# A change to a kernel

A Trainium2 kernel in Tile for eight cores. Each change is traced through the code before it is run; then its result is given, and at the end why.

## The inputs

From the reference program:

~~~python
kernel_name = 'mk_prb_d1_jaxref_r8_6e9a6e'
~~~

The reference program's inputs, by name, type and shape, before any split over the cores:

~~~text
L0_attn_x: bfloat16 [16, 256, 256]
L0_attn_wq: bfloat16 [256, 256]
L0_attn_wk: bfloat16 [256, 256]
L0_attn_wv: bfloat16 [256, 256]
L0_attn_wo: bfloat16 [256, 256]
L0_attn_fq1_w: bfloat16 [16, 16]
L0_attn_fq1_b: bfloat16 [16]
L0_attn_fq2_w: bfloat16 [16, 16]
L0_attn_fq2_b: bfloat16 [16]
L0_attn_fk1_w: bfloat16 [16, 16]
L0_attn_fk1_b: bfloat16 [16]
L0_attn_fk2_w: bfloat16 [16, 16]
L0_attn_fk2_b: bfloat16 [16]
L0_attn_norm_w: bfloat16 [16]
L0_ffn_router_w: bfloat16 [8, 256]
L0_ffn_gate_w: bfloat16 [8, 512, 256]
L0_ffn_up_w: bfloat16 [8, 512, 256]
L0_ffn_down_w: bfloat16 [8, 256, 512]
~~~

## The kernel

This version passes the check below.

~~~python
from contextlib import ExitStack
from concourse import mybir
BF = mybir.dt.bfloat16
F32 = mybir.dt.float32
ALU = mybir.AluOpType
ACTF = mybir.ActivationFunctionType
AX = mybir.AxisListType
ENG = mybir.EngineType
ALL = ("core_a", "core_b", "hbm")
GROUPS = [list(range(8))]
CAP = 128
def input_shard_spec():
    return {
        "L0_attn_x": (ALL, None, None),
        "L0_ffn_gate_w": (ALL, None, None),
        "L0_ffn_up_w": (ALL, None, None),
        "L0_ffn_down_w": (ALL, None, None),
    }
def kernel(tc, ins, outs):
    nc = tc.nc
    V, S, G, T = nc.vector, nc.scalar, nc.gpsimd, nc.tensor
    x, out = ins["L0_attn_x"], outs[0]
    with tc.sbuf_pool(name="cst", bufs=1) as cp, tc.sbuf_pool(name="rot", bufs=2) as rp, tc.psum_pool(
        name="ps", bufs=4
    ) as pp, ExitStack() as es:
        order = es.enter_context(ExitStack())
        order.enter_context(tc.manual_schedule(engines={ENG.PE, ENG.DVE, ENG.Activation, ENG.Pool}))
        def mm(shape, dt=F32):
            return pp.tile(shape, dt, name="mm", tag="mm", bufs=7)
        def sb(name, shape, dt=BF):
            return cp.tile(shape, dt, name=name)
        gw = sb("gw", [128, 4, 256])
        uw = sb("uw", [128, 4, 256])
        dw = sb("dw", [128, 2, 512])
        xs = sb("xs", [128, 4, 256])
        wn = sb("wn", [128, 4, 2, 256])
        fw = sb("fw", [16, 4, 16])
        fb = sb("fb", [16, 5])
        rw = sb("rw", [8, 256])
        nc.sync.dma_start(
            out=xs[:].rearrange("p (b s) d -> p b s d", b=2), in_=x[:, :, :].rearrange("b (s p) d -> p b s d", p=128)
        )
        S.dma_start(out=uw[:], in_=ins["L0_ffn_up_w"][0].rearrange("(a p) h -> p a h", p=128))
        nc.sync.dma_start(out=gw[:], in_=ins["L0_ffn_gate_w"][0].rearrange("(a p) h -> p a h", p=128))
        nc.sync.dma_start(out=rw[:], in_=ins["L0_ffn_router_w"][:, :])
        for i, n in enumerate(["fq1", "fq2", "fk1", "fk2"]):
            nc.sync.dma_start(out=fw[:, i, :], in_=ins[f"L0_attn_{n}_w"][:, :])
        for i, n in ((2, "wv"), (1, "wk"), (0, "wq"), (3, "wo")):
            (nc.sync if i == 3 else S).dma_start(
                out=wn[:, i], in_=ins[f"L0_attn_{n}"][:, :].rearrange("(a p) d -> p a d", p=128)
            )
        ones = sb("ones", [128, 128])
        ident = sb("ident", [128, 128])
        rep = sb("rep", [16, 128])
        bd = sb("bd", [128, 128])
        bdq = sb("bdq", [128, 128])
        cmask = sb("cmask", [128, 64])
        upper = sb("upper", [128, 128])
        em4 = sb("em4", [128, 4], F32)
        emask = sb("emask", [128, 2], F32)
        lmask = sb("lmask", [128, 8, 8], F32)
        mhalf = sb("mhalf", [128, 32], F32)
        slot = sb("slot", [128, CAP])
        V.memset(ones[:], 1.0)
        V.memset(mhalf[:], -0.5)
        V.memset(em4[:], 1.0)
        V.memset(lmask[:], 1.0)
        def asel(o, i, pat, op, base, cm):
            G.affine_select(out=o, in_=i, pattern=pat, compare_op=op, fill=0.0, base=base, channel_multiplier=cm)
        asel(ident[:], ones[:], [[1, 128]], ALU.is_equal, 0, -1)
        G.dma_start(out=dw[:], in_=ins["L0_ffn_down_w"][0].rearrange("(a p) h -> p a h", p=128))
        asel(rep[:], ones[0:16, :], [[0, 8], [1, 16]], ALU.is_equal, 0, -1)
        asel(bd[:], ones[:], [[-16, 8], [0, 16]], ALU.is_ge, 0, 1)
        asel(bd[:], bd[:], [[16, 8], [0, 16]], ALU.is_ge, 15, -1)
        asel(lmask[:], lmask[:], [[1, 8], [-1, 8]], ALU.is_gt, 0, 0)
        asel(upper[:], ones[:], [[1, 128]], ALU.is_gt, 0, -1)
        G.iota(slot[:], pattern=[[1, CAP]], base=1, channel_multiplier=0, allow_small_or_imprecise_dtypes=True)
        asel(em4[:], em4[:], [[-32, 4]], ALU.is_ge, 0, 1)
        asel(em4[:], em4[:], [[32, 4]], ALU.is_ge, 15, -1)
        G.dma_start(out=fb[:, 0:1], in_=ins["L0_attn_fq1_b"][:].unsqueeze(1))
        def late_constants():
            for i, n in enumerate(["fq2_b", "fk1_b", "fk2_b", "norm_w"]):
                G.dma_start(out=fb[:, i + 1 : i + 2], in_=ins[f"L0_attn_{n}"][:].unsqueeze(1))
            for a in range(2):
                asel(cmask[a * 64 : a * 64 + 64, :], ones[a * 64 : a * 64 + 64, 0:64], [[1, 64]], ALU.is_ge, 0, -1)
        gum = sb("gum", [128, 4, 512])
        dm = sb("dm", [128, 4, 256])
        gua = sb("gua", [128, 8, 4, 512])
        da = sb("da", [128, 8, 4, 256])
        osb = sb("osb", [128, 4, 256])
        oall = [sb(f"oall{b}", [128, 8, 512]) for b in range(4)]
        most = sb("most", [16, 1], F32)
        mosts = sb("mosts", [16, 8, 1], F32)
        def busy(n):
            ps = mm([128, 128])
            for _ in range(n):
                T.matmul(ps[:], lhsT=ones[:], rhs=ones[:], start=True, stop=True)
        st = sb("st", [128, 4, 6], F32)
        mv = sb("mv", [128, 4, 2], F32)
        rs = sb("rs", [128, 4], F32)
        nm = sb("nm", [128, 4], F32)
        nr = sb("nr", [128, 4], F32)
        xn = sb("xn", [128, 4, 256])
        xT = sb("xT", [128, 2, 512])
        xnT = sb("xnT", [128, 2, 512])
        rwT = sb("rwT", [128, 2, 8])
        sw = sb("sw", [128, 8], F32)
        lg = sb("lg", [128, 4, 8], F32)
        pr = sb("pr", [128, 4, 8], F32)
        wk = sb("wk", [128, 4, 8], F32)
        wkb = sb("wkb", [128, 4, 8])
        keep = sb("keep", [128, 4, 8])
        slots = sb("slots", [128, 4, 8])
        mx = sb("mx", [128, 4], F32)
        sm = sb("sm", [128, 4], F32)
        gt = sb("gt", [128, 4, 8, 8], F32)
        eq = sb("eq", [128, 4, 8, 8], F32)
        def transposed(dst, src, eng):
            for k in range(2):
                ps = mm([128, 512], BF)
                for t in range(4):
                    T.transpose(ps[:, t * 128 : t * 128 + 128], src[:, t, k * 128 : k * 128 + 128], ident[:])
                eng[k](dst[:, k, :], ps[:])
        busy(22)
        for t in range(4):
            V.bn_stats(st[:, t, :], xs[:, t, :])
        for t in range(4):
            V.bn_aggr(mv[:, t, :], st[:, t, :])
        V.tensor_scalar_add(rs[:], mv[:, :, 1], 1e-5)
        G.tensor_tensor(out=rs[:], in0=rs[:], in1=mhalf[:, 0:4], op=ALU.pow)
        V.tensor_scalar_mul(nm[:], mv[:, :, 0], -1.0)
        transposed(xT, xs, (S.copy, V.tensor_copy))
        for w, src in enumerate((gw, uw)):
            for k in range(2):
                ps = mm([128, 512], BF)
                for a in range(4):
                    T.transpose(ps[:, a * 128 : a * 128 + 128], src[:, a, k * 128 : k * 128 + 128], ident[:])
                (V.tensor_copy if k else S.copy)(gum[:, w * 2 + k, :], ps[:])
        for c in range(2):
            ps = mm([128, 2, 256], BF)
            for a in range(2):
                for k in range(2):
                    T.transpose(
                        ps[:, a, k * 128 : k * 128 + 128],
                        dw[:, k, (2 * c + a) * 128 : (2 * c + a) * 128 + 128],
                        ident[:],
                    )
            (V.tensor_copy if c else S.copy)(dm[:, 2 * c : 2 * c + 2, :], ps[:])
        late_constants()
        cc = es.enter_context(
            tc.collective(
                replica_groups=GROUPS, shared_outs=[gua[:], da[:], mosts[:]] + [o[:] for o in oall], sems=7
            )
        )
        def gather(dst, src, sem):
            i = cc.remote_dma_broadcast_einops(dst, src, remote_sem=sem, repeat="R p f -> S p R f")
            cc.wait_inc(sem, i, acquire=[dst])
        gather(gua[:].rearrange("p r a f -> p r (a f)"), gum[:].rearrange("p a f -> p (a f)"), cc.sems[0])
        gather(da[:].rearrange("p r a f -> p r (a f)"), dm[:].rearrange("p a f -> p (a f)"), cc.sems[1])
        vb = sb("vb", [128, 4, 16, 2, 16])
        G.memset(vb[:], 0.0)
        ps = mm([128, 2, 8], BF)
        for k in range(2):
            T.transpose(ps[:, k, :], rw[:, k * 128 : k * 128 + 128], ident[0:8, 0:8])
        V.tensor_copy(rwT[:], ps[:])
        busy(6)
        psw = mm([128, 8])
        for k in range(2):
            T.matmul(psw[:], lhsT=ones[:], rhs=rwT[:, k], start=k == 0, stop=k == 1)
        psl = mm([128, 4, 8])
        for t in range(4):
            for k in range(2):
                T.matmul(psl[:, t], lhsT=xT[:, k, t * 128 : t * 128 + 128], rhs=rwT[:, k], start=k == 0, stop=k == 1)
        V.tensor_copy(sw[:], psw[:])
        def wide(a):
            return a.unsqueeze(2).broadcast_to([128, 4, 8])
        def center():
            for t in range(4):
                V.scalar_tensor_tensor(lg[:, t], sw[:], nm[:, t : t + 1], psl[:, t], op0=ALU.mult, op1=ALU.add)
        def choose(b):
            ts = slice(2 * b, 2 * b + 2)
            p, g, q = pr[:, ts], gt[:, ts], eq[:, ts]
            pj = p.unsqueeze(2).broadcast_to([128, 2, 8, 8])
            pe = p.unsqueeze(3).broadcast_to([128, 2, 8, 8])
            lm = lmask[:].unsqueeze(1).broadcast_to([128, 2, 8, 8])
            return [
                lambda: V.tensor_tensor(out=q, in0=pj, in1=pe, op=ALU.is_equal),
                lambda: V.tensor_tensor(out=g, in0=pj, in1=pe, op=ALU.is_gt),
                lambda: V.tensor_tensor(out=q, in0=q, in1=lm, op=ALU.mult),
                lambda: V.tensor_tensor(out=g, in0=g, in1=q, op=ALU.add),
                lambda: V.tensor_tensor(out=g, in0=g, in1=pj, op=ALU.mult),
                lambda: V.tensor_reduce(out=wk[:, ts], in_=g, axis=AX.X, op=ALU.add),
                lambda: V.tensor_single_scalar(keep[:, ts], wk[:, ts], 0.9, op=ALU.is_le),
                lambda: enlist(b),
                lambda: V.tensor_tensor(out=wkb[:, ts], in0=keep[:, ts], in1=p, op=ALU.mult),
            ]
        def enlist(b):
            ps = mm([128, 2, 8])
            for t in range(2):
                T.matmul(ps[:, t], lhsT=upper[:], rhs=keep[:, 2 * b + t], start=True, stop=t == 0)
            T.matmul(ps[:, 1], lhsT=ones[:], rhs=keep[:, 2 * b], start=False, stop=True)
            ts = slice(2 * b, 2 * b + 2)
            V.scalar_tensor_tensor(slots[:, ts], ps[:], 1.0, keep[:, ts], op0=ALU.add, op1=ALU.mult)
        chain = iter(
            [
                center,
                lambda: V.tensor_tensor(out=lg[:], in0=lg[:], in1=wide(rs[:]), op=ALU.mult),
                lambda: V.tensor_reduce(out=mx[:], in_=lg[:], axis=AX.X, op=ALU.max),
                lambda: V.tensor_tensor(out=lg[:], in0=lg[:], in1=wide(mx[:]), op=ALU.subtract),
                lambda: S.activation(pr[:], lg[:], ACTF.Exp),
                lambda: V.tensor_reduce(out=sm[:], in_=pr[:], axis=AX.X, op=ALU.add),
                lambda: V.reciprocal(sm[:], sm[:]),
                lambda: V.tensor_tensor(out=pr[:], in0=pr[:], in1=wide(sm[:]), op=ALU.mult),
                *choose(0),
                *choose(1),
            ]
        )
        def router(n):
            for _ in range(n):
                next(chain)()
        frep = sb("frep", [16, 4, 8, 16])
        fbd = sb("fbd", [128, 4, 128])
        bias = sb("bias", [128, 5], F32)
        wt = sb("wt", [128, 5, 2, 256])
        wot = sb("wot", [128, 2, 256])
        q = sb("q", [128, 2, 512])
        kk = sb("kk", [128, 2, 512])
        qeo = sb("qeo", [128, 2, 2, 512])
        kt = sb("kt", [128, 4, 256])
        def fold(i):
            wi, f = ((0, 0), (0, 1), (1, 2), (1, 3), (2, None))[i]
            ps = mm([128, 2, 256])
            for k in range(2):
                for g in range(2):
                    T.matmul(
                        ps[:, k, g * 128 : g * 128 + 128],
                        lhsT=wn[:, wi, g, k * 128 : k * 128 + 128],
                        rhs=ident[:] if f is None else fbd[:, f],
                        start=True,
                        stop=True,
                    )
            S.copy(wt[:, i], ps[:])
        def project(dst, b, g):
            pa, pb = mm([128, 512]), mm([128, 512])
            for pt, i in ((pa, b), (pb, b + 1)):
                for k in range(2):
                    T.matmul(
                        pt[:],
                        lhsT=wt[:, i, k, g * 128 : g * 128 + 128],
                        rhs=xnT[:, k, :],
                        start=k == 0,
                        stop=k == 1,
                    )
            t1 = rp.tile([128, 512], BF, name="t1")
            S.activation(t1[:], pa[:], ACTF.Identity, bias=bias[:, b : b + 1])
            V.scalar_tensor_tensor(dst[:, g], pb[:], bias[:, b + 1 : b + 2], t1[:], op0=ALU.add, op1=ALU.mult)
        def values(t):
            ps = mm([128, 16, 16])
            for k in range(2):
                T.matmul(ps[:], lhsT=xnT[:, k, t * 128 : t * 128 + 128], rhs=wt[:, 4, k], start=k == 0, stop=k == 1)
            S.copy(vb[0:64, t, :, 0, :], ps[0:64])
            S.copy(vb[64:128, t, :, 1, :], ps[64:128])
        over = sb("over", [1, 1], mybir.dt.int32)
        def longest():
            ps = mm([16, 2, 8])
            for t in range(4):
                T.matmul(ps[:, t // 2], lhsT=ones[:, 0:16], rhs=keep[:, t], start=t % 2 == 0, stop=t % 2 == 1)
            V.tensor_reduce(out=most[:], in_=ps[:], axis=AX.XY, op=ALU.max)
            gather(mosts[:], most[:], cc.sems[6])
        def overflow():
            V.tensor_reduce(out=over[:], in_=mosts[0:1], axis=AX.XY, op=ALU.max)
        hot = sb("hot", [128, 4, 8, CAP])
        spread = sb("spread", [CAP, 4, 8, 128])
        xe = sb("xe", [128, 2, 8, 2, CAP])
        ws = sb("ws", [CAP, 2, 8], F32)
        def mark(ids, t):
            V.tensor_tensor(
                out=hot[:, t],
                in0=ids[:].unsqueeze(1).broadcast_to([128, 8, CAP]),
                in1=slots[:, t].unsqueeze(2).broadcast_to([128, 8, CAP]),
                op=ALU.is_equal,
            )
        def route_x(b, e):
            ps = mm([128, 2, 2, CAP])
            for d in range(2):
                for k in range(2):
                    for t in range(2):
                        T.matmul(
                            ps[:, d, k],
                            lhsT=xn[:, 2 * b + t, k * 128 : k * 128 + 128],
                            rhs=hot[:, 2 * b + t, e + d],
                            start=t == 0,
                            stop=t == 1,
                        )
            (V.tensor_copy if e % 4 == 2 else S.copy)(xe[:, b, e : e + 2], ps[:])
        def route_y(b):
            ps = mm([CAP, 8])
            for e in range(8):
                for t in range(2):
                    T.matmul(
                        ps[:, e : e + 1],
                        lhsT=hot[:, 2 * b + t, e],
                        rhs=wkb[:, 2 * b + t, e : e + 1],
                        start=t == 0,
                        stop=t == 1,
                    )
            V.tensor_copy(ws[:, b], ps[:])
            for t in range(2 * b, 2 * b + 2):
                ps = mm([CAP, 8, 128], BF)
                for e in range(8):
                    T.transpose(ps[:, e], hot[:, t, e], ident[:])
                (V.tensor_copy if t % 2 else S.copy)(spread[:, t], ps[:])
        oT = sb("oT", [128, 2, 512])
        kvs = sb("kvs", [128, 2, 2, 3, 128])
        sT = sb("sT", [128, 2, 4, 2, 2, 2, 64])
        def states(b):
            for g in range(2):
                ps = mm([128, 3, 8, 16])
                for j in range(3):
                    for i in range(j + 1):
                        t, a = 2 * b + i // 2, i % 2
                        T.matmul(
                            ps[:, j],
                            lhsT=kt[:, t, g * 128 : g * 128 + 128],
                            rhs=vb[:, t, g * 8 : g * 8 + 8, a, :],
                            start=i == 0,
                            stop=i == j,
                        )
                V.tensor_tensor(
                    out=kvs[:, b, g],
                    in0=ps[:].rearrange("p j h e -> p j (h e)"),
                    in1=bd[:].unsqueeze(1).broadcast_to([128, 3, 128]),
                    op=ALU.mult,
                )
        def scores(b, half):
            pss = {r: mm([128, 2, 2, 2, 64]) for r in (2 * half, 2 * half + 1)}
            for tt in range(2):
                for g in range(2):
                    for a in range(2):
                        c0 = (2 * b + tt) * 128 + a * 64
                        for r in pss:
                            T.matmul(
                                pss[r][a * 64 : a * 64 + 64, tt, g],
                                lhsT=kk[r * 32 : r * 32 + 32, g, c0 : c0 + 64],
                                rhs=qeo[r * 32 : r * 32 + 32, g, :, c0 : c0 + 64],
                                start=True,
                                stop=True,
                            )
            for r in pss:
                V.tensor_tensor(
                    out=sT[:, b, r].rearrange("p a b c f -> p (a b c) f"),
                    in0=pss[r][:].rearrange("p a b c f -> p (a b c) f"),
                    in1=cmask[:].unsqueeze(1).broadcast_to([128, 8, 64]),
                    op=ALU.mult,
                )
        def heads(b):
            po = mm([128, 2, 16, 16])
            for tt in range(2):
                rows = po[tt * 64 : tt * 64 + 64]
                t = 2 * b + tt
                first = True
                for a in range(2):
                    j = 2 * tt + a
                    if j == 0:
                        continue
                    for g in range(2):
                        c0 = t * 128 + a * 64
                        T.matmul(
                            rows[:, a, g * 8 : g * 8 + 8],
                            lhsT=q[:, g, c0 : c0 + 64],
                            rhs=kvs[:, b, g, j - 1],
                            start=first,
                            stop=False,
                            skip_group_check=True,
                        )
                        first = False
                for h in range(16):
                    p, par = h // 2, h % 2
                    T.matmul(
                        rows[:, :, h, :],
                        lhsT=sT[:, b, p % 4, tt, p // 4, par, :],
                        rhs=vb[:, t, h],
                        start=False,
                        stop=h == 15,
                        skip_group_check=True,
                    )
            sq = rp.tile([128, 32, 16], F32, name="sq")
            ob = rp.tile([128, 32, 16], F32, name="ob")
            ms = rp.tile([128, 32], F32, name="ms")
            on = rp.tile([128, 2, 256], BF, name="on")
            pv = po[:].rearrange("p a h e -> p (a h) e")
            S.activation(sq[:], pv, ACTF.Square, scale=0.25)
            S.copy(ob[:], pv)
            V.tensor_reduce(out=ms[:], in_=sq[:], axis=AX.X, op=ALU.add)
            V.tensor_scalar_add(ms[:], ms[:], 1e-5)
            G.tensor_tensor(out=ms[:], in0=ms[:], in1=mhalf[:], op=ALU.pow)
            G.tensor_tensor(
                out=on[:].rearrange("p a (h e) -> p (a h) e", e=16),
                in0=ob[:],
                in1=ms[:].unsqueeze(2).broadcast_to([128, 32, 16]),
                op=ALU.mult,
            )
            return on
        def turn(b, on):
            ps = mm([128, 2, 2, 128], BF)
            for k in range(2):
                for a in range(2):
                    T.transpose(ps[:, k, a], on[:, a, k * 128 : k * 128 + 128], ident[:])
            for k in range(2):
                dst = oT[:, k, b * 256 : b * 256 + 256].rearrange("p (t a c) -> p a t c", t=2, a=2)
                V.tensor_copy(dst, ps[:, k].rearrange("p a (t c) -> p a t c", t=2))
        def hidden(b, e):
            pg, pu = mm([128, 4, CAP]), mm([128, 4, CAP])
            for pt, o in ((pg, 0), (pu, 2)):
                for i in range(4):
                    for k in range(2):
                        T.matmul(
                            pt[:, i],
                            lhsT=gua[:, e, o + k, i * 128 : i * 128 + 128],
                            rhs=xe[:, b, e, k],
                            start=k == 0,
                            stop=k == 1,
                        )
            sg = rp.tile([128, 4, CAP], BF, name="sg")
            h = rp.tile([128, 4, CAP], BF, name="h", bufs=3)
            S.activation(sg[:], pg[:], ACTF.Silu)
            V.tensor_tensor(out=h[:], in0=pu[:], in1=sg[:], op=ALU.mult)
            return h
        def down(b, e, h):
            py = mm([CAP, 256])
            for i in range(4):
                T.matmul(py[:], lhsT=h[:, i], rhs=da[:, e, i], start=i == 0, stop=i == 3)
            y = rp.tile([CAP, 256], BF, name="y", bufs=3)
            S.activation(y[:], py[:], ACTF.Copy, scale=ws[:, b, e : e + 1])
            return y
        def scatter(b, e, y, acc):
            for t in range(2):
                T.matmul(
                    acc[:, t],
                    lhsT=spread[:, 2 * b + t, e],
                    rhs=y[:],
                    start=e == 0 and t == 0,
                    stop=e == 7,
                    skip_group_check=True,
                )
        def experts(b, after=()):
            acc = pp.tile([128, 2, 256], F32, name="acc", tag="acc", bufs=1)
            hs, ys = {}, {}
            for i in range(10):
                if i < 8:
                    hs[i] = hidden(b, i)
                if 0 <= i - 1 < 8:
                    ys[i - 1] = down(b, i - 1, hs[i - 1])
                if 0 <= i - 2:
                    scatter(b, i - 2, ys[i - 2], acc)
                for at, fn in after:
                    if at == i:
                        fn(acc)
            return acc
        def center_x(t):
            if t == 2:
                S.activation(xn[:, t], xs[:, t], ACTF.Identity, bias=nr[:, t : t + 1], scale=rs[:, t : t + 1])
            else:
                (G if t == 3 else V).tensor_scalar(
                    xn[:, t], xs[:, t], nm[:, t : t + 1], rs[:, t : t + 1], op0=ALU.add, op1=ALU.mult
                )
        router(1)
        V.tensor_tensor(out=nr[:], in0=nm[:], in1=rs[:], op=ALU.mult)
        router(2)
        for t in (3, 2, 0):
            center_x(t)
        router(2)
        center_x(1)
        V.tensor_copy(frep[:], fw[:].unsqueeze(2).broadcast_to([16, 4, 8, 16]))
        psf = mm([128, 4, 128])
        for i in range(4):
            T.matmul(psf[:, i], lhsT=frep[:, i].rearrange("p a b -> p (a b)"), rhs=rep[:], start=True, stop=True)
        fold(4)
        router(2)
        transposed(xnT, xn, (S.copy, V.tensor_copy))
        router(2)
        V.tensor_tensor(
            out=fbd[:, 1:4], in0=psf[:, 1:4], in1=bd[:].unsqueeze(1).broadcast_to([128, 3, 128]), op=ALU.mult
        )
        router(2)
        V.tensor_scalar_mul(bdq[:], bd[:], 0.25)
        router(1)
        V.tensor_tensor(out=fbd[:, 0], in0=psf[:, 0], in1=bdq[:], op=ALU.mult)
        fold(2)
        fold(3)
        ps = mm([128, 5])
        T.matmul(ps[:], lhsT=rep[:], rhs=fb[:], start=True, stop=True)
        router(2)
        V.tensor_copy(bias[:], ps[:])
        router(1)
        V.tensor_scalar_mul(bias[:, 0:1], bias[:, 0:1], 0.25)
        router(1)
        mark(slot, 0)
        router(1)
        mark(slot, 1)
        project(kk, 2, 0)
        project(kk, 2, 1)
        V.tensor_reduce(out=emask[:, 0:1], in_=em4[:], axis=AX.X, op=ALU.add)
        V.tensor_scalar(emask[:, 1:2], emask[:, 0:1], -1.0, 1.0, op0=ALU.mult, op1=ALU.add)
        fold(0)
        fold(1)
        for t in range(4):
            values(t)
        route_x(0, 0)
        route_x(0, 2)
        project(q, 0, 0)
        route_x(0, 4)
        route_x(0, 6)
        project(q, 0, 1)
        route_y(0)
        for g in range(2):
            for par in range(2):
                V.tensor_scalar_mul(qeo[:, g, par], q[:, g], emask[:, par : par + 1])
        for t in range(0, 4, 2):
            ps = mm([128, 2, 256], BF)
            for d in range(2):
                for g in range(2):
                    c0 = (t + d) * 128
                    T.transpose(ps[:, d, g * 128 : g * 128 + 128], kk[:, g, c0 : c0 + 128], ident[:])
            (V.tensor_copy if t else S.copy)(kt[:, t : t + 2], ps[:])
        states(0)
        def weights_o():
            ps = mm([128, 2, 256], BF)
            for k in range(2):
                for o in range(2):
                    T.transpose(ps[:, k, o * 128 : o * 128 + 128], wn[:, 3, o, k * 128 : k * 128 + 128], ident[:])
            S.activation(wot[:], ps[:], ACTF.Copy, scale=bias[:, 4:5])
        on = {}
        def attend(b):
            on[b] = heads(b)
        ov = out[:, :, :].rearrange("(r b) (s p) d -> p b r s d", r=8, p=128)
        def project_out(b, acc):
            for t in range(2):
                for k in range(2):
                    T.matmul(
                        acc[:, t],
                        lhsT=oT[:, k, (2 * b + t) * 128 : (2 * b + t) * 128 + 128],
                        rhs=wot[:, k],
                        start=False,
                        stop=False,
                        skip_group_check=True,
                    )
                T.matmul(
                    acc[:, t], lhsT=ident[:], rhs=xs[:, 2 * b + t], start=False, stop=False, skip_group_check=True
                )
        def finish(b, acc):
            V.tensor_copy(osb[:, 2 * b], acc[:, 0])
            S.copy(osb[:, 2 * b + 1], acc[:, 1])
        def send(b, o):
            gather(oall[o][:], osb[:, 2 * b : 2 * b + 2].rearrange("p t d -> p (t d)"), cc.sems[2 + o])
            for t in range(2):
                for r in range(2):
                    nc.sync.dma_start(
                        out=ov[:, b, 4 * r : 4 * r + 4, t],
                        in_=oall[o][:, 4 * r : 4 * r + 4, t * 256 : t * 256 + 256],
                    )
        acc = None
        for b in range(2):
            if b == 0:
                acc = experts(
                    0,
                    (
                        (0, lambda _: router(2)),
                        (0, lambda _: scores(0, 0)),
                        (1, lambda _: router(2)),
                        (1, lambda _: scores(0, 1)),
                        (2, lambda _: router(2)),
                        (2, lambda _: states(1)),
                        (3, lambda _: router(3)),
                        (2, lambda _: attend(0)),
                        (3, lambda _: scores(1, 0)),
                        (4, lambda _: scores(1, 1)),
                        (5, lambda _: attend(1)),
                        (5, lambda _: mark(slot, 2)),
                        (6, lambda _: mark(slot, 3)),
                        (7, lambda _: route_x(1, 0)),
                        (8, lambda _: route_x(1, 2)),
                        (4, lambda _: weights_o()),
                        (8, lambda _: turn(0, on[0])),
                        (8, lambda _: longest()),
                        (9, lambda acc: project_out(0, acc)),
                        (9, lambda _: route_y(1)),
                    ),
                )
            else:
                acc = experts(
                    1,
                    (
                        (0, lambda _: route_x(1, 4)),
                        (1, lambda _: route_x(1, 6)),
                        (2, lambda _: turn(1, on[1])),
                        (3, lambda _: overflow()),
                        (4, lambda acc: project_out(1, acc)),
                    ),
                )
            finish(b, acc)
            send(b, b)
        order.close()
        rv = nc.values_load(over[:], min_val=0, max_val=256)
        with tc.If(rv > CAP):
            for n in range(1, 2):
                rest = sb(f"rest{n}", [128, CAP])
                V.tensor_scalar_add(rest[:], slot[:], float(n * CAP))
                for b in range(2):
                    for t in range(2):
                        mark(rest, 2 * b + t)
                    for e in range(0, 8, 2):
                        route_x(b, e)
                    route_y(b)
                    acc = experts(b)
                    V.tensor_tensor(
                        out=osb[:, 2 * b : 2 * b + 2], in0=acc[:], in1=osb[:, 2 * b : 2 * b + 2], op=ALU.add
                    )
            for b in range(2):
                send(b, 2 + b)
~~~

## The check

Each version is built for the chip and then run in the instruction-level simulator with its race detector on. The run must end, and the outputs must be finite and agree with the reference within bounds. A version can fail by a data race, a semaphore race, a deadlock, NaN or inf, wrong values, a read of memory that it has not written, or a refusal by the build. The simulator fills memory that was never written with NaN and refuses most reads of bytes that still belong to an earlier tile. Tile gives a tile its slot at its first write; tiles of one tag take their slots in the order in which the code first writes them, while other ready work may be reordered; a deadlock over slots is found when the kernel is built.

## Change 1, to the kernel above

~~~diff
--- before.py
+++ after.py
@@ -146,7 +146,6 @@
                         ident[:],
                     )
             (V.tensor_copy if c else S.copy)(dm[:, 2 * c : 2 * c + 2, :], ps[:])
-        late_constants()
         cc = es.enter_context(
             tc.collective(
                 replica_groups=GROUPS, shared_outs=[gua[:], da[:], mosts[:]] + [o[:] for o in oall], sems=7
@@ -157,8 +156,6 @@
             cc.wait_inc(sem, i, acquire=[dst])
         gather(gua[:].rearrange("p r a f -> p r (a f)"), gum[:].rearrange("p a f -> p (a f)"), cc.sems[0])
         gather(da[:].rearrange("p r a f -> p r (a f)"), dm[:].rearrange("p a f -> p (a f)"), cc.sems[1])
-        vb = sb("vb", [128, 4, 16, 2, 16])
-        G.memset(vb[:], 0.0)
         ps = mm([128, 2, 8], BF)
         for k in range(2):
             T.transpose(ps[:, k, :], rw[:, k * 128 : k * 128 + 128], ident[0:8, 0:8])
@@ -293,7 +290,7 @@
                             stop=t == 1,
                         )
             (V.tensor_copy if e % 4 == 2 else S.copy)(xe[:, b, e : e + 2], ps[:])
-        def route_y(b):
+        def route_w(b):
             ps = mm([CAP, 8])
             for e in range(8):
                 for t in range(2):
@@ -305,6 +302,7 @@
                         stop=t == 1,
                     )
             V.tensor_copy(ws[:, b], ps[:])
+        def route_y(b):
             for t in range(2 * b, 2 * b + 2):
                 ps = mm([CAP, 8, 128], BF)
                 for e in range(8):
@@ -430,7 +428,7 @@
             py = mm([CAP, 256])
             for i in range(4):
                 T.matmul(py[:], lhsT=h[:, i], rhs=da[:, e, i], start=i == 0, stop=i == 3)
-            y = rp.tile([CAP, 256], BF, name="y", bufs=3)
+            y = rp.tile([CAP, 256], BF, name="y", bufs=5)
             S.activation(y[:], py[:], ACTF.Copy, scale=ws[:, b, e : e + 1])
             return y
         def scatter(b, e, y, acc):
@@ -446,17 +444,21 @@
         def experts(b, after=()):
             acc = pp.tile([128, 2, 256], F32, name="acc", tag="acc", bufs=1)
             hs, ys = {}, {}
-            for i in range(10):
+            lag = 4 if after and b == 0 else 2
+            for i in range(8 + lag):
                 if i < 8:
                     hs[i] = hidden(b, i)
                 if 0 <= i - 1 < 8:
                     ys[i - 1] = down(b, i - 1, hs[i - 1])
-                if 0 <= i - 2:
-                    scatter(b, i - 2, ys[i - 2], acc)
+                if 0 <= i - lag:
+                    scatter(b, i - lag, ys[i - lag], acc)
                 for at, fn in after:
                     if at == i:
                         fn(acc)
             return acc
+        def silu_table():
+            one = sb("one", [1, 1], F32)
+            S.activation(one[:], ones[0:1, 0:1], ACTF.Silu)
         def center_x(t):
             if t == 2:
                 S.activation(xn[:, t], xs[:, t], ACTF.Identity, bias=nr[:, t : t + 1], scale=rs[:, t : t + 1])
@@ -464,66 +466,69 @@
                 (G if t == 3 else V).tensor_scalar(
                     xn[:, t], xs[:, t], nm[:, t : t + 1], rs[:, t : t + 1], op0=ALU.add, op1=ALU.mult
                 )
+        vb = sb("vb", [128, 4, 16, 2, 16])
         router(1)
         V.tensor_tensor(out=nr[:], in0=nm[:], in1=rs[:], op=ALU.mult)
-        router(2)
         for t in (3, 2, 0):
             center_x(t)
+        late_constants()
+        G.memset(vb[:], 0.0)
+        router(2)
+        V.tensor_copy(frep[:], fw[:].unsqueeze(2).broadcast_to([16, 4, 8, 16]))
         router(2)
         center_x(1)
-        V.tensor_copy(frep[:], fw[:].unsqueeze(2).broadcast_to([16, 4, 8, 16]))
         psf = mm([128, 4, 128])
         for i in range(4):
             T.matmul(psf[:, i], lhsT=frep[:, i].rearrange("p a b -> p (a b)"), rhs=rep[:], start=True, stop=True)
         fold(4)
-        router(2)
-        transposed(xnT, xn, (S.copy, V.tensor_copy))
-        router(2)
+        busy(8)
         V.tensor_tensor(
             out=fbd[:, 1:4], in0=psf[:, 1:4], in1=bd[:].unsqueeze(1).broadcast_to([128, 3, 128]), op=ALU.mult
         )
-        router(2)
+        router(1)
         V.tensor_scalar_mul(bdq[:], bd[:], 0.25)
+        router(1)
+        transposed(xnT, xn, (S.copy, V.tensor_copy))
+        silu_table()
         router(1)
         V.tensor_tensor(out=fbd[:, 0], in0=psf[:, 0], in1=bdq[:], op=ALU.mult)
         fold(2)
         fold(3)
+        router(4)
         ps = mm([128, 5])
         T.matmul(ps[:], lhsT=rep[:], rhs=fb[:], start=True, stop=True)
-        router(2)
         V.tensor_copy(bias[:], ps[:])
         router(1)
         V.tensor_scalar_mul(bias[:, 0:1], bias[:, 0:1], 0.25)
+        router(2)
+        project(kk, 2, 0)
         router(1)
         mark(slot, 0)
         router(1)
         mark(slot, 1)
-        project(kk, 2, 0)
+        values(0)
+        values(1)
         project(kk, 2, 1)
+        values(2)
+        values(3)
+        fold(0)
+        fold(1)
         V.tensor_reduce(out=emask[:, 0:1], in_=em4[:], axis=AX.X, op=ALU.add)
         V.tensor_scalar(emask[:, 1:2], emask[:, 0:1], -1.0, 1.0, op0=ALU.mult, op1=ALU.add)
-        fold(0)
-        fold(1)
-        for t in range(4):
-            values(t)
-        route_x(0, 0)
-        route_x(0, 2)
-        project(q, 0, 0)
-        route_x(0, 4)
-        route_x(0, 6)
-        project(q, 0, 1)
-        route_y(0)
-        for g in range(2):
+        def queries(g):
+            project(q, 0, g)
             for par in range(2):
                 V.tensor_scalar_mul(qeo[:, g, par], q[:, g], emask[:, par : par + 1])
-        for t in range(0, 4, 2):
+        def keys(t):
             ps = mm([128, 2, 256], BF)
             for d in range(2):
                 for g in range(2):
                     c0 = (t + d) * 128
                     T.transpose(ps[:, d, g * 128 : g * 128 + 128], kk[:, g, c0 : c0 + 128], ident[:])
             (V.tensor_copy if t else S.copy)(kt[:, t : t + 2], ps[:])
-        states(0)
+        for e in range(0, 8, 2):
+            route_x(0, e)
+        route_w(0)
         def weights_o():
             ps = mm([128, 2, 256], BF)
             for k in range(2):
@@ -534,23 +539,26 @@
         def attend(b):
             on[b] = heads(b)
         ov = out[:, :, :].rearrange("(r b) (s p) d -> p b r s d", r=8, p=128)
-        def project_out(b, acc):
+        def project_out(b, acc, first):
             for t in range(2):
                 for k in range(2):
                     T.matmul(
                         acc[:, t],
                         lhsT=oT[:, k, (2 * b + t) * 128 : (2 * b + t) * 128 + 128],
                         rhs=wot[:, k],
-                        start=False,
+                        start=first and k == 0 and t == 0,
                         stop=False,
                         skip_group_check=True,
                     )
                 T.matmul(
-                    acc[:, t], lhsT=ident[:], rhs=xs[:, 2 * b + t], start=False, stop=False, skip_group_check=True
+                    acc[:, t], lhsT=ident[:], rhs=xs[:, 2 * b + t], start=False, stop=first, skip_group_check=True
                 )
-        def finish(b, acc):
-            V.tensor_copy(osb[:, 2 * b], acc[:, 0])
-            S.copy(osb[:, 2 * b + 1], acc[:, 1])
+        part = sb("part", [128, 2, 256], F32)
+        def finish_first():
+            ps = mm([128, 2, 256])
+            project_out(0, ps, True)
+            V.tensor_tensor(out=osb[:, 0:2], in0=ps[:], in1=part[:], op=ALU.add)
+            send(0, 0)
         def send(b, o):
             gather(oall[o][:], osb[:, 2 * b : 2 * b + 2].rearrange("p t d -> p (t d)"), cc.sems[2 + o])
             for t in range(2):
@@ -559,47 +567,52 @@
                         out=ov[:, b, 4 * r : 4 * r + 4, t],
                         in_=oall[o][:, 4 * r : 4 * r + 4, t * 256 : t * 256 + 256],
                     )
-        acc = None
-        for b in range(2):
-            if b == 0:
-                acc = experts(
-                    0,
-                    (
-                        (0, lambda _: router(2)),
-                        (0, lambda _: scores(0, 0)),
-                        (1, lambda _: router(2)),
-                        (1, lambda _: scores(0, 1)),
-                        (2, lambda _: router(2)),
-                        (2, lambda _: states(1)),
-                        (3, lambda _: router(3)),
-                        (2, lambda _: attend(0)),
-                        (3, lambda _: scores(1, 0)),
-                        (4, lambda _: scores(1, 1)),
-                        (5, lambda _: attend(1)),
-                        (5, lambda _: mark(slot, 2)),
-                        (6, lambda _: mark(slot, 3)),
-                        (7, lambda _: route_x(1, 0)),
-                        (8, lambda _: route_x(1, 2)),
-                        (4, lambda _: weights_o()),
-                        (8, lambda _: turn(0, on[0])),
-                        (8, lambda _: longest()),
-                        (9, lambda acc: project_out(0, acc)),
-                        (9, lambda _: route_y(1)),
-                    ),
-                )
-            else:
-                acc = experts(
-                    1,
-                    (
-                        (0, lambda _: route_x(1, 4)),
-                        (1, lambda _: route_x(1, 6)),
-                        (2, lambda _: turn(1, on[1])),
-                        (3, lambda _: overflow()),
-                        (4, lambda acc: project_out(1, acc)),
-                    ),
-                )
-            finish(b, acc)
-            send(b, b)
+        acc = experts(
+            0,
+            (
+                (0, lambda _: queries(0)),
+                (1, lambda _: queries(1)),
+                (1, lambda _: keys(0)),
+                (2, lambda _: route_y(0)),
+                (2, lambda _: keys(2)),
+                (2, lambda _: states(0)),
+                (3, lambda _: scores(0, 0)),
+                (3, lambda _: router(2)),
+                (4, lambda _: scores(0, 1)),
+                (4, lambda _: router(2)),
+                (5, lambda _: attend(0)),
+                (5, lambda _: states(1)),
+                (5, lambda _: router(3)),
+                (6, lambda _: scores(1, 0)),
+                (6, lambda _: router(2)),
+                (7, lambda _: scores(1, 1)),
+                (7, lambda _: mark(slot, 2)),
+                (8, lambda _: attend(1)),
+                (8, lambda _: mark(slot, 3)),
+                (9, lambda _: route_x(1, 0)),
+                (9, lambda _: route_w(1)),
+                (9, lambda _: weights_o()),
+            ),
+        )
+        S.copy(part[:], acc[:])
+        acc = experts(
+            1,
+            (
+                (0, lambda _: route_x(1, 2)),
+                (0, lambda _: route_x(1, 4)),
+                (1, lambda _: route_x(1, 6)),
+                (1, lambda _: route_y(1)),
+                (2, lambda _: turn(0, on[0])),
+                (2, lambda _: longest()),
+                (3, lambda _: finish_first()),
+                (4, lambda _: turn(1, on[1])),
+                (5, lambda acc: project_out(1, acc, False)),
+                (6, lambda _: overflow()),
+            ),
+        )
+        V.tensor_copy(osb[:, 2], acc[:, 0])
+        S.copy(osb[:, 3], acc[:, 1])
+        send(1, 1)
         order.close()
         rv = nc.values_load(over[:], min_val=0, max_val=256)
         with tc.If(rv > CAP):
@@ -611,6 +624,7 @@
                         mark(rest, 2 * b + t)
                     for e in range(0, 8, 2):
                         route_x(b, e)
+                    route_w(b)
                     route_y(b)
                     acc = experts(b)
                     V.tensor_tensor(
~~~

### Trace

1. Hunks in order.
 - `late_constants()` leaves the place before `tc.collective` (fb columns 1 to 4, cmask). The `vb` tile and its memset also move later.
 - `route_y` splits into `route_w` (writes `ws`) and `route_y` (writes `spread`).
 - Tag `y` goes from 3 to 5 bufs. `experts` gets `lag`: 4 for the first b=0 call, else 2. `silu_table` adds a [1,1] tile `one`.
 - The prologue is reordered: router counts, `center_x`, `busy(8)`, `transposed(xnT)`, projects, values, folds.
 - `queries(g)` and `keys(t)` become functions called from the experts loop.
 - `project_out` gets `first`. New are `part` (F32, 2 KiB) and `finish_first`, which takes an `mm` bank and uses sem 2.
 - Both callback lists are rewritten. `finish` is replaced by separate copies, and `route_w(b)` joins the overflow branch.

2. Moved constants: does a reader come before `late_constants()`? It is now called after `center_x` 3, 2, 0. fb columns 1 to 4 are read by `T.matmul(ps[:], lhsT=rep[:], rhs=fb[:], ...)`, well after. cmask is read in `scores`, from experts trip 3. `G.memset(vb[:], 0.0)` follows on Pool, and the first `S.copy(vb[0:64, t, ...])` is in `values(0)`, later. Each tile is still written before its readers in program order, and Tile places the semaphores, DMA completion included.

3. Those four `G.dma_start` calls now sit inside the collective context, behind the remote broadcasts. Can a Pool wait on `cc.sems[0]` block them for ever? The lines inside `wait_inc` are not shown. Its matching broadcast precedes it in every core's program and its sources `gum` and `dm` need nothing from `late_constants`. A wait there would delay the constants but form no cycle.

4. Router chain: 8 entries plus 9 plus 9, so indices 0 to 25. Running totals in the new prologue: 1, 3, 5 (Exp, index 4, done), 6, 7, 8, 12, 13, 15, 16, 17.
 - `center_x` for 3, 2 and 0 now runs after only `center`. It needs `nm`, `rs` and `nr`, and `V.tensor_tensor(out=nr...)` stands just before it.
 - At 15, keep for b=0 (index 14) is done; at 16 `enlist(0)` writes slots, then `mark(slot, 0)`; at 17 wkb is done, then `mark(slot, 1)`.
 - In experts: trip 3 gives 19, trip 4 gives 21, trip 5 gives 24 (keep for b=1, index 23), trip 6 gives 26 (`enlist(1)`, wkb). `mark(slot, 2)` is at trip 7. The iterator ends exactly at 26, with no StopIteration.

5. Prologue data. `frep` is written before the `psf` matmuls. `center_x(1)` precedes `transposed(xnT, ...)`, so all four slices of xn exist. `fbd[:, 1:4]` and `bd` precede `fold(2)` and `fold(3)`; `fbd[:, 0]` precedes `fold(0)`. `bias` is copied, then column 0 scaled, before `project(kk, 2, 0)`. `project` with b=2 reads wt 2 and 3 (folded); `values` reads wt 4 (`fold(4)`, early). `queries` reads wt 0 and 1, folded before experts, and `emask`, also set by then.

6. `psf` lives longer: is there a slot cycle in the 7 `mm` bufs? Between its first write and `fbd[:, 0]`, the last reader, the code takes fold 1, busy 1 and transposed 2. That is 5 tiles with psf, and the others' readers stand earlier in program order. No eighth tile waits on a later instruction.

7. `silu_table` reads `ones[0:1, 0:1]` (memset early) and writes `one`, which nobody reads. ScalarE takes bf16 in SBUF and writes F32 there. `router` has already issued Exp, so this only changes which table set is active.

8. Experts b=0, lag 4, range(12). Trip 0: `hidden(0,0)`, `queries(0)`. Trip 1: `hidden(0,1)`, `down(0,0)` with `ws[:, 0]` from `route_w(0)`, `queries(1)`, `keys(0)`. Trip 2: `route_y(0)`, `keys(2)`, `states(0)`. Trip 4: `scatter(0,0)` reads `spread[:, 0..1]`, written at trip 2. Trip 11: `scatter(0,7)` ends the group. All callbacks are at 9 or below.

9. Does tag `y` hold lag 4? y_j is allocated at trip j+1 and last read at j+4. After `down` at trip 6, y_2 to y_5 are live. y_5 takes the slot of y_0, whose scatter was at trip 4. Five slots exceed the four live. `h` is still consumed one trip later, so three suffice.

10. Attention order. `scores(0,0)` at trip 3 needs both g of `qeo`: trips 0 and 1. `states(0)` reads kt 0 and 1 from `keys(0)`; `states(1)` at 5 reads kt 2 and 3 from `keys(2)`. `attend(0)` at 5 follows scores at 3 and 4; `attend(1)` at 8 follows scores at 6 and 7 and `states(1)`. The two `on` tiles use two bufs and are read by `turn(0)` and `turn(1)` in the second call, with no third allocation before.

11. Second batch, lag 2. Trip 9 of the first call runs `route_x(1, 0)` and `route_w(1)` after marks 2 and 3. Then `hidden(1,0)` and `hidden(1,1)` find xe 0 and 1. Trip 0 routes e=2 to 5, ahead of `hidden(1,2)`; trip 1 routes 6 and 7. `route_y(1)` at trip 1 precedes `scatter(1,0)` at trip 2.

12. `acc` has one slot. Does the second acc overwrite the first unread? `S.copy(part[:], acc[:])` is emitted between the calls; the second acc is first written at trip 2, so its slot waits for that copy. The copy has no dependence on later work, so it cannot block.

13. `finish_first` at trip 3. `turn(0, on[0])` at trip 2 fills oT columns 0 to 255, and `weights_o` ran at trip 9 earlier. In `project_out(0, ps, True)` only t=0, k=0 has `start=True`. The Trainium skill's PSUM page says this clears bits for the whole 2 KiB bank on the written quadrants; M is 128, so all four. t=1, k=0 therefore finds clear bits and overwrites; k=1 and the identity matmul add. The data of t=0 is not cleared again. The tile is 2*256*4 = 2048 bytes, one bank.

14. The add takes `ps` from PSUM and `part` from SBUF, one PSUM input, legal on VectorE. `osb[:, 0:2]` = experts + attention output + xs, the former sum. For b=1, `project_out(1, acc, False)` at trip 5 adds after the start at trip 2 and after `turn(1)` at 4; the last scatter is at 9. The two final copies read one bank from DVE and ACT; Tile serializes same-bank accesses by two engines.

15. Semaphores. Sems 0, 1, 6, 2, 3 each serve one gather on the main path; 4 and 5 stay in the branch. `longest` sends at trip 2 after keep is complete, and `overflow` reads at 6. `send(0, 0)` writes `oall[0]`, which no earlier access touches. No semaphore gains a second increment source.

16. Space. Large tiles come to about 167 KiB in cst with small masks adding about 4 KiB, rot about 20 KiB, plus `part` 2 KiB: roughly 192 to 194 KiB against about 208. PSUM stays 7 + 1 banks. In the overflow branch `after=()` gives lag 2, and `route_w` and `route_y` both run before `experts(b)`.

17. Forecast: no fault found. The riskiest new access is the unstarted half of the `finish_first` bank; it closes on `start=first and k == 0 and t == 0`, which clears the whole bank. The remaining doubt is the unseen collective code around the moved Pool DMAs. A pass is expected.

Verdict before the run: it passes the check (chance of passing: 86 in 100).

### Result

The version passed the check.

## Why change 1 passed

A near version read memory that it had not written, or went out of bounds:

~~~text
concourse.bass_interp.WorkerFailure: Worker process crashed during simulation: 1 (exit code 1), 5 (exit code 1)
Worker 1 raised RuntimeError: Attempt to read data for sbuf tensor ws_309 (id: 70) accessed memory that's uninitialized
(The other workers' errors are in this exception's `raised`, and on stderr.)
~~~

From that version to this one:

~~~diff
--- before.py
+++ after.py
@@ -291,5 +291,5 @@
                         )
             (V.tensor_copy if e % 4 == 2 else S.copy)(xe[:, b, e : e + 2], ps[:])
-        def route_y(b):
+        def route_w(b):
             ps = mm([CAP, 8])
             for e in range(8):
@@ -303,4 +303,5 @@
                     )
             V.tensor_copy(ws[:, b], ps[:])
+        def route_y(b):
             for t in range(2 * b, 2 * b + 2):
                 ps = mm([CAP, 8, 128], BF)
@@ -528,4 +529,5 @@
         for e in range(0, 8, 2):
             route_x(0, e)
+        route_w(0)
         def weights_o():
             ps = mm([128, 2, 256], BF)
@@ -589,4 +591,5 @@
                 (8, lambda _: mark(slot, 3)),
                 (9, lambda _: route_x(1, 0)),
+                (9, lambda _: route_w(1)),
                 (9, lambda _: weights_o()),
             ),
@@ -622,4 +625,5 @@
                     for e in range(0, 8, 2):
                         route_x(b, e)
+                    route_w(b)
                     route_y(b)
                     acc = experts(b)
~~~

The easiest place to break is `ws`. `down(b, e, h)` reads it in `S.activation(y[:], py[:], ACTF.Copy, scale=ws[:, b, e : e + 1])`, starting with `down(0, 0)` on trip 1. The change postpones `route_y(0)` to trip 2 and `route_y(1)` to trip 1 of the second call, where callbacks follow that trip's `down`. Only `spread` can wait that long, because `scatter` first reads it on trip 4 and trip 2 respectively.

Splitting out `route_w` keeps it right. `route_w(0)` runs before the first `experts` call, and `route_w(1)` on trip 9 of that call, after `router` has reached 26 and written `wkb` for b=1.

In the near version `V.tensor_copy(ws[:, b], ps[:])` was still inside `route_y`, so both calls' first `down` preceded the write. Its message names `ws_309` as "uninitialized". It names no instruction, but the activation in `down` is the only reader of `ws`, and its first use in the code is `down(0, 0)`. The deciding rule comes from the code and the message: a tile that an activation reads as its `scale`, like `ws`, must be written before its first reader in program order, and Tile's dependencies do not move a later write ahead of it.

The earlier kernel was protected by `route_y(0)` before `experts` and `route_y(1)` on trip 9.

On a chip. No chip run of this version is shown, and a pass in the simulator leaves that open.

The trace in hindsight. The forecast was right. Step 8 decided it: it sets `down(0,0)` on trip 1 against `ws[:, 0]` from `route_w(0)`. Step 11 places `route_w(1)` on trip 9 but does not name `down(1,0)` as its reader. Recounts agree: `router` 17 then 19, 21, 24, 26; four live `y` tiles; about 167 KiB of large tiles. Step 17 ranked the `finish_first` bank above `ws`, where the near version broke. Step 3 rested on left-out collective lines; by default `cc.wait_inc` executes nothing and holds no engine, so its doubt closes. The pass closes the doubt kept in step 17 for the simulator only.

To carry over. When a helper that fills two buffers is called later in a software pipeline, find the first reader of each buffer by trip and by order within the trip, since callbacks run after that trip's `down`.
